# A change to a kernel

A Trainium2 kernel in raw Bass. Each change is traced through the code before it is run; then its result is given, and at the end why.

## The inputs

From the reference program:

~~~python
kernel_name = 'mk_decoder_postln_d1_seqx_r8_ea30e3'
~~~

The reference program's inputs, by name, type and shape:

~~~text
x: float32 [2, 256, 256]
ctx_2048: float32 [2, 512, 256]
mask_BxS2_ik0: int32 [2, 512]
L0_attn_W_in: float32 [256, 768]
L0_attn_b_in: float32 [768]
L0_attn_W_out: float32 [256, 256]
L0_attn_b_out: float32 [256]
L0_attn_gamma: float32 [256]
L0_attn_beta: float32 [256]
L0_xattn_Wq: float32 [256, 256]
L0_xattn_bq: float32 [256]
L0_xattn_Wk: float32 [256, 256]
L0_xattn_bk: float32 [256]
L0_xattn_Wv: float32 [256, 256]
L0_xattn_bv: float32 [256]
L0_xattn_Wo: float32 [256, 256]
L0_xattn_bo: float32 [256]
L0_xattn_ln_gamma: float32 [256]
L0_xattn_ln_beta: float32 [256]
L0_xattn_residual_scale: float32 []
L0_ffn_gate_w: float32 [704, 256]
L0_ffn_up_w: float32 [704, 256]
L0_ffn_down_w: float32 [256, 704]
L0_ffn_gate_s: float32 [704]
L0_ffn_up_s: float32 [704]
L0_ffn_down_s: float32 [256]
~~~

## The kernel

This version passes the check below. Parts that the changes do not touch are left out, as marked.

~~~python
from contextlib import ExitStack
import numpy as np
import concourse.bass as bass
from concourse import mybir
ALU = mybir.AluOpType
ACT = mybir.ActivationFunctionType
F32 = mybir.dt.float32
BF16 = mybir.dt.bfloat16
I32 = mybir.dt.int32
P = 128
B = 2
S = 256
T = 512
D = 256
ROT = D // 2
DC = D // P
TT = S // P
KT = T // P
NH = 16
HD = D // NH
HG = 4
NG = NH // HG
FC = 6
EPS = 1e-5
SCORE_SCALE = 1.0 / np.sqrt(HD)
E_LOW = float(np.exp(np.float32(-50.0)))
E_HIGH = float(np.exp(np.float32(50.0)))
MASKED = -3.0e38
STEPS = NG * KT
NE = 4
Q_PARTS = (0, 1, 2, 0, 1, 2, 0, 1)
K_PARTS = (0, 0, 0, 1, 1, 1, 2, 2)
C_GAMMA, C_BETA, C_BIN, C_BQ, C_BK, C_GS, C_US, C_RS = 0, 2, 4, 6, 8, 10, 16, 22
NCOL = 23
# ... lines 35 to 42 stand in the diff
        self.before = {}
        count = [0] * 8
        last = {}
        for name, banks in jobs:
# ... lines 47 to 53 left out
def after_weigh(b, s):
    jobs = []
    g = s // KT - 1
    if s % KT == 1 and g >= 0:
        jobs.append(("pvt", b, g))
    if s % KT == 3 and g == 1:
        jobs.append(("ctxt", b, 0))
    if b > 0:
        jobs += {1: [("pvt", b - 1, NG - 1)], 3: [("ctxt", b - 1, 1)], 5: [("delta", b - 1)],
                 13: [("x2t", b - 1)]}.get(s, [])
    return jobs
def plan():
    jobs = [
# ... lines 67 to 77 stand in the diff
        g = s // KT
        if s % KT == 0:
            jobs.append((("pv", b, g), [4 + g % 2]))
        for job in after_weigh(b, s):
            jobs.append((job, [7 if job[0] in ("delta", "x2t") else 6 + job[-1] % 2 if job[0] == "pvt" else 7]))
    jobs += [(("pvt", 1, NG - 1), [6]), (("gate", 0, 0), [0]), (("ctxt", 1, 1), [7]), (("up", 0, 0), [2]),
             (("delta", 1), [6]), (("gate", 0, 1), [1]), (("up", 0, 1), [3]),
             (("gate", 0, 2), [0]), (("up", 0, 2), [2]), (("down", 0, 0), [4]), (("x2t", 1), [7]),
             (("down", 0, 1), [5]),
             (("gate", 1, 0), [1]), (("up", 1, 0), [3]), (("gate", 1, 1), [0]), (("up", 1, 1), [2]),
             (("gate", 1, 2), [1]), (("up", 1, 2), [3]), (("down", 1, 0), [6]), (("down", 1, 1), [7])]
    return Plan(jobs), [name for name, _ in jobs]
PLAN, ORDER = plan()
def decoder_layer(nc, x, ctx_t, mask_cols, cols, rows, rope_cos, rope_sin, w_in, w_out,
                  wq_t, wk_t, wv_t, wo_t, gate_t, up_t, down_t, out):
    with ExitStack() as stack:
        def sb(name, shape, dt=F32):
            return stack.enter_context(nc.sbuf_tensor(name, shape, dt))
        def sem(name):
            return stack.enter_context(nc.semaphore(name))
        def per_batch(name):
            return [sem(f"{name}{b}") for b in range(B)]
        w_in_sb = sb("w_in_sb", [P, DC, 3 * D])
        w_out_sb = sb("w_out_sb", [P, DC, D])
        wq_sb = sb("wq_sb", [P, DC, D])
        wk_sb = sb("wk_sb", [P, DC, D])
        wv_sb = sb("wv_sb", [P, DC, D])
# ... lines 105 to 107 left out
        down_sb = sb("down_sb", [P, FC, D])
        col = sb("col", [P, NCOL])
        row = sb("row", [P, NROW])
# ... lines 111 to 120 left out
        mean_var = sb("mean_var", [P, B, TT, 2])
        var_eps = sb("var_eps", [P, B, TT])
        rstd = sb("rstd", [P, B, TT])
        rstd_rs = sb("rstd_rs", [P, B, TT])
# ... lines 125 to 136 left out
        x1 = sb("x1", [P, B * TT, D])
        x1b = sb("x1b", [P, B * TT, D])
        x1_t = sb("x1_t", [P, DC, B * S])
        ctx_sb = sb("ctx_sb", [P, DC, B * T])
        k_rest = sb("k_rest", [P, DC, T])
        k_part = [sb(f"k_part{i}", [P, DC, T], BF16) for i in range(3)]
        q_rest = sb("q_rest", [P, DC, S])
        q_part = [sb(f"q_part{i}", [P, DC, S], BF16) for i in range(3)]
        k_stack = sb("k_stack", [P, B, NH, T], BF16)
        q_stack = sb("q_stack", [P, B, NH, S], BF16)
# ... lines 147 to 152 left out
        delta = turned[:].rearrange("p t a r -> p t (a r)")
        x2 = x2b[:]
        x2_t = z_t[:]
        silu = k_rest[:].rearrange("p c (a s) -> p c a s", a=2)
        hidden = ctx_sb[:].rearrange("p c (f s) -> p (c f) s", s=S)[:, 0:FC]
        final = z[:]
        ps = stack.enter_context(nc.psum_tensor("ps", [P, 8, 512], F32))
        q_scratch = nc.dram_tensor("q_scratch", (B, 3, HD, NH, S), BF16, kind="Internal").ap()
        k_scratch = nc.dram_tensor("k_scratch", (B, 3, HD, NH, T), BF16, kind="Internal").ap()
        loaded = {n: sem(f"loaded_{n}") for n in
                  ("x0", "x1", "col", "row", "late_row", "cos", "sin", "mask", "ctx0", "ctx1", "wk", "wv", "w_kv", "w_q", "w_out",
                   "wq", "wo", "gate", "up", "down")}
        bank_filled = [sem(f"bank_filled{k}") for k in range(8)]
        bank_taken = [sem(f"bank_taken{k}") for k in range(8)]
        const_ready = sem("const_ready")
        ident_ready = sem("ident_ready")
        mask_ready = sem("mask_ready")
        res_ready = sem("res_ready")
        v_ones = sem("v_ones")
        var_ready = sem("var_ready")
        rstd_ready = sem("rstd_ready")
        dve_step = sem("dve_step")
        pool_step = sem("pool_step")
        z_ready = per_batch("z_ready")
        crossed_ready = per_batch("crossed_ready")
        prod_ready = per_batch("prod_ready")
        norms_ready, pair_ready = per_batch("norms_ready"), per_batch("pair_ready")
        x1_ready, x1b_ready, x2_ready = per_batch("x1_ready"), per_batch("x1b_ready"), per_batch("x2_ready")
        k1_ready, krest_ready = per_batch("k1_ready"), per_batch("krest_ready")
        k2_ready, k3_ready = per_batch("k2_ready"), per_batch("k3_ready")
        q1_ready, qrest_ready = per_batch("q1_ready"), per_batch("qrest_ready")
        q2_ready, q3_ready = per_batch("q2_ready"), per_batch("q3_ready")
        k_stored = [[sem(f"k_stored{b}{i}") for i in range(3)] for b in range(B)]
        q_stored = [[sem(f"q_stored{b}{i}") for i in range(3)] for b in range(B)]
# ... lines 187 to 192 stand in the diff
            banks, n = PLAN.at[job]
            return bank_filled[banks[0]], n
        def taken(*job):
            banks, n = PLAN.at[job]
            return bank_taken[banks[0]], n
        def bank(*job):
            return PLAN.at[job][0][0]
        def full(*job):
            return bank_filled[bank(*job)], 1
        def take(*job):
            return bank_taken[bank(*job)], 1
        def used(n):
            if n % KT == KT - 1:
                return filled("pv", *divmod(n // KT, NG))
            return weights_used, n - n // KT + 1
        def exp_of(b, s):
            return b * STEPS + s + 1
        block = stack.enter_context(nc.Block())
        @block.sync
        def _(sp):
            def by_chunk(a):
                return a.rearrange("(c p) n -> p c n", p=P)
            def batch(b, n):
                return slice(n * b, n * (b + 1))
            x_v = x.rearrange("(t p) d -> p t d", p=P)
            sp.dma_start(x_sb[:, batch(0, TT)], x_v[:, batch(0, TT)]).then_inc(loaded["x0"], 16)
            sp.dma_start(w_in_sb[:, :, D:], by_chunk(w_in)[:, :, D:]).then_inc(loaded["w_kv"], 16)
            sp.dma_start(x_sb[:, batch(1, TT)], x_v[:, batch(1, TT)]).then_inc(loaded["x1"], 16)
            sp.dma_start(row[:, 0:R_BV], rows[:, 0:R_BV].to_broadcast([P, R_BV])).then_inc(loaded["row"], 16)
            sp.dma_start(cos[:], rope_cos.rearrange("(t p) d -> p t d", p=P)).then_inc(loaded["cos"], 16)
            sp.dma_start(sin[:], rope_sin.rearrange("(t p) d -> p t d", p=P)).then_inc(loaded["sin"], 16)
            sp.dma_start(w_in_sb[:, :, 0:D], by_chunk(w_in)[:, :, 0:D]).then_inc(loaded["w_q"], 16)
            sp.dma_start(w_out_sb[:], by_chunk(w_out)).then_inc(loaded["w_out"], 16)
            sp.dma_start(wk_sb[:], by_chunk(wk_t)).then_inc(loaded["wk"], 16)
            sp.dma_start(ctx_sb[:, :, batch(0, T)], by_chunk(ctx_t)[:, :, batch(0, T)]).then_inc(loaded["ctx0"], 16)
            sp.dma_start(wq_sb[:], by_chunk(wq_t)).then_inc(loaded["wq"], 16)
            sp.dma_start(wv_sb[:], by_chunk(wv_t)).then_inc(loaded["wv"], 16)
            sp.dma_start(row[:, R_BV:], rows[:, R_BV:].to_broadcast([P, NROW - R_BV])).then_inc(loaded["late_row"], 16)
            sp.dma_start(ctx_sb[:, :, batch(1, T)], by_chunk(ctx_t)[:, :, batch(1, T)]).then_inc(loaded["ctx1"], 16)
            sp.dma_start(wo_sb[:], by_chunk(wo_t)).then_inc(loaded["wo"], 16)
            sp.dma_start(gate_sb[:], by_chunk(gate_t)).then_inc(loaded["gate"], 16)
            sp.dma_start(up_sb[:], by_chunk(up_t)).then_inc(loaded["up"], 16)
            sp.dma_start(down_sb[:], by_chunk(down_t)).then_inc(loaded["down"], 16)
            def store_part(scratch, part, i, b, stored_):
# ... lines 237 to 243 stand in the diff
                store_part(q_scratch, q_part, i, b, q_stored)
            def stack_k(b, i):
                n, blocks = K_PARTS.index(i), K_PARTS.count(i)
                sp.wait_ge(k_stored[b][i], 16)
                sp.dma_start(k_stack[HD * n:HD * (n + blocks), b].rearrange("p h t -> p (h t)"),
                             k_scratch[b, i].rearrange("d h t -> d (h t)").unsqueeze(0).to_broadcast(
                                 [blocks, HD, NH * T])).then_inc(k_stacked[b], 16)
# ... lines 251 to 274 stand in the diff
            sp.wait_ge(stored, 16 * B * TT)
        @block.gpsimd
        def _(pool):
            steps = [0]
            def link(ins):
                steps[0] += 1
                ins.then_inc(pool_step, 1)
                pool.wait_ge(pool_step, steps[0])
            nc.gpsimd.memset(power[:], -0.5).then_inc(const_ready, 1)
            link(nc.gpsimd.memset(ident[:], 0.0))
# ... lines 285 to 294 left out
            nc.gpsimd.memset(v_sb[:, 0:KT], 1.0).then_inc(v_ones, 1)
            def cross_terms(b):
                pool.wait_ge(loaded["sin"], 16)
                pool.wait_ge(*taken("kv", b, 0))
                pool.wait_ge(*taken("kv", b, 1))
                if b > 0:
                    pool.wait_ge(prod_ready[b - 1], 2)
                for odd in range(2):
                    for t in range(TT):
                        last = nc.gpsimd.tensor_tensor(
                            crossed[:, t, :, odd::2], kv[:, t, :, 1 - odd:ROT:2],
                            sin[:, t, odd::2].unsqueeze(1).to_broadcast([P, 2, ROT // 2]), ALU.mult)
                last.then_inc(crossed_ready[b], 1)
            def norms(b):
                pool.wait_ge(norms_ready[b], 2 * TT)
                link(nc.gpsimd.tensor_tensor(norm_inv[:, b], norm_sq[:, b], power[:, 0:4].rearrange("p (a c) -> p a c", a=2), ALU.pow))
                nc.gpsimd.tensor_tensor(pair_inv[:, b], norm_inv[:, b, :, 0], norm_inv[:, b, :, 1], ALU.mult).then_inc(pair_ready[b], 1)
# ... lines 312 to 315 left out
            nc.gpsimd.memset(v_sb[:, KT:2 * KT], 1.0).then_inc(v_ones, 1)
            inverse_root(0)
            inverse_root(1)
            pool.wait_ge(loaded["late_row"], 16)
            for b in range(B):
                pool.wait_ge(x1_ready[b], 2)
# ... lines 322 to 327 stand in the diff
                pool.wait_ge(var_ready, uses[0])
                link(nc.gpsimd.tensor_tensor(rstd[:, b, :], var_eps[:, b, :], power[:, 0:TT], ALU.pow))
                nc.gpsimd.tensor_tensor(rstd_rs[:, b, :], rstd[:, b, :],
                                        res2[:, 0:1].to_broadcast([P, TT]), ALU.mult).then_inc(rstd_ready, 1)
# ... lines 332 to 341 left out
        def _(act):
            act.dma_start(col[:], cols).then_inc(loaded["col"], 16)
            act.dma_start(mask_sb[:], mask_cols).then_inc(loaded["mask"], 16)
            def k_first(b, c):
                act.wait_ge(*filled("k", b, c))
                if b > 0:
# ... lines 348 to 359 stand in the diff
                    act.wait_ge(q_stored[b - 1][0], 16)
                for c in range(DC):
                    last = nc.scalar.activation(q_part[0][:, c, :], ps[:, bank("q", b), S * c:S * (c + 1)], ACT.Identity,
                                                bias=col[:, C_BQ + c:C_BQ + c + 1])
                last.then_inc(q1_ready[b], 1)
            def q_second(b):
                act.wait_ge(*taken("q", b))
                if b > 0:
                    act.wait_ge(q_stored[b - 1][1], 16)
                nc.scalar.activation(q_part[1][:], q_rest[:], ACT.Copy).then_inc(q2_ready[b], 1)
            def z_scale(b):
                act.wait_ge(*filled("zt", b))
                for c in range(DC):
                    last = nc.scalar.activation(z_t[:, c, S * b:S * (b + 1)], ps[:, bank("zt", b), S * c:S * (c + 1)],
                                                ACT.Identity, scale=col[:, C_GAMMA + c:C_GAMMA + c + 1],
                                                bias=col[:, C_BETA + c:C_BETA + c + 1])
                last.then_inc(*take("zt", b))
            def square_norms(b, t):
                if b > 0 and t == 0:
                    act.wait_ge(norms_ready[b - 1], 2 * TT)
                act.wait_ge(*taken("kv", b, t))
# ... lines 381 to 383 left out
            def copy_t(job, b, dst):
                act.wait_ge(*filled(job, b))
                nc.scalar.activation(dst[:, :, S * b:S * (b + 1)],
                                     ps[:, bank(job, b), :].rearrange("p (c s) -> p c s", c=DC), ACT.Copy).then_inc(*take(job, b))
            nc.scalar.preload_act_table(ACT.Exp)
            act.wait_ge(loaded["col"], 16)
            z_scale(0)
            square_norms(0, 0)
            z_scale(1)
            square_norms(0, 1)
# ... lines 394 to 410 stand in the diff
                    kt = s % KT
                    e = exp_of(b, s)
                    act.wait_ge(*filled("scores", b, s))
                    if e > NE:
                        act.wait_ge(*used(e - NE - 1))
                    k0 = bank("scores", b, s)
                    nc.scalar.activation(weights[:, (e - 1) % NE], ps[:, k0:k0 + 2, :].rearrange("p a (h s) -> p (a h) s", h=2),
                                         ACT.Exp, scale=SCORE_SCALE,
                                         bias=mask_bias[:, b * KT + kt:b * KT + kt + 1]).then_inc(*take("scores", b, s))
# ... lines 420 to 426 stand in the diff
                pair[0] += 1
                if pair[0] > 2:
                    before = pair[0] - 3
                    act.wait_ge(*taken("up", before // (FC // 2), before % (FC // 2)))
                for i in range(2):
                    last = nc.scalar.activation(silu[:, (pair[0] - 1) % 2, i, :], ps[:, bank("gate", b, m), S * i:S * (i + 1)], ACT.Silu,
                                         scale=col[:, C_GS + 2 * m + i:C_GS + 2 * m + i + 1])
                last.then_inc(*take("gate", b, m))
            for m in range(FC // 2):
                silus(0, m)
            copy_t("x2t", 1, x2_t)
            for m in range(FC // 2):
                silus(1, m)
        @block.vector
        def _(dve):
            steps = [0]
            def link(ins):
                steps[0] += 1
                ins.then_inc(dve_step, 1)
                dve.wait_ge(dve_step, steps[0])
            roots, root_of = [0], [0] * B
            def row_of(start, width=D):
                return row[:, start:start + width].unsqueeze(1).to_broadcast([P, TT, width])
            def moments(b, src, scale=None, eps=EPS, tiles=range(TT)):
                tiles = list(tiles)
                for t in tiles:
                    last = nc.vector.bn_stats(stats[:, b, t, :], src(t))
# ... lines 454 to 458 left out
                nc.vector.tensor_scalar(var_eps[:, b, a:z_], mean_var[:, b, a:z_, 1], 1.0 if scale is None else scale,
                                        eps, ALU.mult, ALU.add).then_inc(var_ready, 1)
                roots[0] += 1
                root_of[b] = roots[0]
            def normalise(b, src, dst, ready, factor=rstd, tiles=range(TT)):
                dve.wait_ge(rstd_ready, root_of[b])
                for t in tiles:
                    nc.vector.tensor_scalar(dst(t), src(t), mean_var[:, b, t, 0:1], factor[:, b, t:t + 1],
                                            ALU.subtract, ALU.mult).then_inc(ready, 1)
# ... lines 468 to 472 left out
            nc.vector.tensor_scalar(mask_bias[:], mask_sb[:], 0.5, MASKED, ALU.is_le, ALU.mult).then_inc(mask_ready, 1)
# ... lines 474 to 476 left out
            nc.vector.tensor_tensor(res2[:, 1:2], res2[:, 0:1], res2[:, 0:1], ALU.mult).then_inc(res_ready, 1)
            dve.wait_ge(loaded["row"], 16)
# ... lines 479 to 482 left out
            def kv_bias(b, t):
# ... lines 484 to 486 left out
                nc.vector.tensor_tensor(kv[:, t].rearrange("p a d -> p (a d)"), ps[:, bank("kv", b, t), :],
                                        row[:, R_BKV:R_BKV + 2 * D], ALU.add).then_inc(*take("kv", b, t))
            def cosine_terms(b):
                dve.wait_ge(*taken("kv", b, 0))
                dve.wait_ge(*taken("kv", b, 1))
# ... lines 492 to 494 left out
                nc.vector.tensor_tensor(kv_prod[:, b, :, ROT:], kv[:, :, 0, ROT:], kv[:, :, 1, ROT:], ALU.mult).then_inc(prod_ready[b], 1)
            def products(b):
# ... lines 497 to 499 left out
                nc.vector.tensor_tensor(kv_prod[:, b, :, 0:ROT], turned[:, :, 0, :], turned[:, :, 1, :], ALU.mult).then_inc(prod_ready[b], 1)
            def gate_queries(b):
                dve.wait_ge(*filled("a", b))
                nc.vector.tensor_scalar(gate_a[:, b, :], ps[:, bank("a", b), 0:DC], 0.5, 0.5,
                                        ALU.mult, ALU.add).then_inc(*take("a", b))
                dve.wait_ge(*taken("a", b))
                dve.wait_ge(*filled("aq", b))
                for c in range(DC):
                    last = nc.vector.tensor_scalar(aq_t[:, c, S * b:S * (b + 1)], ps[:, bank("aq", b), S * c:S * (c + 1)],
                                            col[:, C_BIN + c:C_BIN + c + 1], gate_a[:, b, c:c + 1],
                                            ALU.add, ALU.mult)
                last.then_inc(*take("aq", b))
            def v_bias(b, n):
                dve.wait_ge(*filled("v", b, n))
                dve.wait_ge(v_ones, b + 1)
                for i in range(2):
                    kt = b * KT + 2 * n + i
                    last = nc.vector.tensor_tensor(v_sb[:, kt, :, 0:HD],
                                            ps[:, bank("v", b, n), D * i:D * (i + 1)].rearrange("p (h d) -> p h d", d=HD),
                                            row[:, R_BV:R_BV + D].rearrange("p (h d) -> p h d", d=HD), ALU.add)
                last.then_inc(*take("v", b, n))
            def stream1_sum(b):
                h1 = x2b[:, TT * b:TT * (b + 1)]
                dve.wait_ge(*filled("y", b))
                nc.vector.tensor_tensor(h1, ps[:, bank("y", b), :].rearrange("p (t d) -> p t d", t=TT), h1,
                                        ALU.add).then_inc(*take("y", b))
                dve.wait_ge(*taken("y", b))
                moments(b, lambda t: x2b[:, TT * b + t, :])
            def stream1_norm(b):
                normalise(b, lambda t: x2b[:, TT * b + t, :], lambda t: x1[:, TT * b + t, :], x1_ready[b])
# ... lines 530 to 544 stand in the diff
                    dve.wait_ge(q3_ready[b - 1], 1)
                for c in range(DC):
                    last = nc.vector.scalar_tensor_tensor(out=q_rest[:, c], in0=ps[:, bank("q", b), S * c:S * (c + 1)],
                                                          scalar=col[:, C_BQ + c:C_BQ + c + 1], in1=q_part[0][:, c],
                                                          op0=ALU.add, op1=ALU.subtract)
                last.then_inc(*take("q", b))
            def q_third(b):
# ... lines 552 to 554 left out
                nc.vector.tensor_tensor(q_part[2][:], q_rest[:], q_part[1][:], ALU.subtract).then_inc(q3_ready[b], 1)
            dve.wait_ge(loaded["cos"], 16)
            kv_bias(0, 0)
            kv_bias(0, 1)
            cosine_terms(0)
# ... lines 560 to 588 stand in the diff
                if n >= 2:
                    dve.wait_ge(*filled("pvt", *divmod(n - 2, NG)))
                nc.vector.tensor_copy(pv_sb[:, n % 2, :], ps[:, bank("pv", b, g), 0:S]).then_inc(*take("pv", b, g))
            def normalise_ctx(b, g):
                dve.wait_ge(*filled("pvt", b, g))
                t_view = ps[:, bank("pvt", b, g), 0:TT * P].rearrange("p (t h r) -> p t h r", t=TT, r=32)
                link(nc.vector.reciprocal(total_inv[:], t_view[:, :, :, HD]))
                for t in range(TT):
                    last = nc.vector.tensor_tensor(
                        ctx_out[:, t, g * HG * HD:(g + 1) * HG * HD].rearrange("p (h d) -> p h d", d=HD),
                        t_view[:, t, :, 0:HD], total_inv[:, t].unsqueeze(2).to_broadcast([P, HG, HD]), ALU.mult)
                last.then_inc(*take("pvt", b, g))
            def take_ctx(b, c):
                dve.wait_ge(*filled("ctxt", b, c))
                if b > 0:
                    dve.wait_ge(*filled("delta", b - 1))
                nc.vector.tensor_copy(ctx_out_t[:, c, :], ps[:, bank("ctxt", b, c), 0:S]).then_inc(*take("ctxt", b, c))
            def stream2_norm(b):
                dve.wait_ge(*filled("delta", b))
                nc.vector.tensor_tensor(delta, ps[:, bank("delta", b), :].rearrange("p (t d) -> p t d", t=TT),
                                        row_of(R_BO), ALU.add).then_inc(*take("delta", b))
# ... lines 610 to 624 stand in the diff
                normalise(b, lambda t: delta[:, t, :], lambda t: x2[:, TT * b + t, :], x2_ready[b])
            dve.wait_ge(res_ready, 2)
            for b in range(B):
                for s in range(STEPS):
                    e = exp_of(b, s)
# ... lines 630 to 635 stand in the diff
                            take_pv(b, g)
                        elif b > 0:
                            take_pv(b - 1, NG - 1)
                    if g >= 0 and s % KT == 2:
                        normalise_ctx(b, g)
                    if s % KT == 0 and g == 2:
# ... lines 642 to 650 left out
                    if b > 0 and s == 10:
                        stream2_sum(b - 1)
# ... lines 653 to 659 left out
            def gated(b, m):
                dve.wait_ge(*filled("up", b, m))
                pair[0] += 1
                dve.wait_ge(*taken("gate", b, m))
                if b > 0:
                    dve.wait_ge(*filled("down", b - 1, TT - 1))
                for i in range(2):
                    last = nc.vector.scalar_tensor_tensor(out=hidden[:, 2 * m + i, :], in0=ps[:, bank("up", b, m), S * i:S * (i + 1)],
                                                   scalar=col[:, C_US + 2 * m + i:C_US + 2 * m + i + 1],
                                                   in1=silu[:, (pair[0] - 1) % 2, i, :], op0=ALU.mult,
                                                   op1=ALU.mult)
                last.then_inc(*take("up", b, m))
            def output(b, tiles):
                tiles = list(tiles)
# ... lines 674 to 685 stand in the diff
            gated(0, 0)
            stream2_norm(1)
            stream2_scale(1)
            stream2_sum(1)
# ... lines 690 to 694 left out
            for m in range(FC // 2):
# ... lines 696 to 699 left out
        def _(pe):
            done = []
            def begin(*job):
                assert ORDER[len(done)] == job, (ORDER[len(done)], job)
                done.append(job)
                for earlier in PLAN.before[job]:
                    pe.wait_ge(*taken(*earlier))
            def transposes(job, src, ready, need):
                begin(*job)
                pe.wait_ge(ready, need)
                for c in range(DC):
                    for t in range(TT):
                        last = nc.tensor.transpose(ps[:, bank(*job), S * c + P * t:S * c + P * (t + 1)],
                                                   src[:, TT * job[1] + t, P * c:P * (c + 1)], ident[:])
                last.then_inc(*full(*job))
# ... lines 715 to 735 left out
            def token_proj(job, w, src, offset):
                begin(*job)
                for t in range(TT):
                    for i in range(DC):
                        last = nc.tensor.matmul(ps[:, bank(*job), D * t:D * (t + 1)],
                                                src[:, i, offset + P * t:offset + P * (t + 1)], w[:, i, :],
                                                start=(i == 0), stop=(i == DC - 1))
                last.then_inc(*full(*job))
# ... lines 744 to 752 left out
            def y_proj(b):
                pe.wait_ge(*taken("aq", b))
                token_proj(("y", b), w_out_sb, aq_t, S * b)
            def q_proj(b):
                pe.wait_ge(*taken("x1t", b))
                feature_proj(("q", b), wq_sb, x1_t)
            pe.wait_ge(ident_ready, 1)
            for _ in range(WARM_UP):
                nc.tensor.transpose(ps[:, 7, 0:P], ident[:], ident[:])
            transposes(("zt", 0), z, z_ready[0], 2)
            pe.wait_ge(loaded["w_kv"], 16)
            pe.wait_ge(*taken("zt", 0))
# ... lines 765 to 769 left out
            pe.wait_ge(*taken("zt", 1))
# ... lines 771 to 781 left out
            transposes(("x1t", 0), x1, x1_ready[0], 2)
            y_proj(1)
            pe.wait_ge(loaded["wq"], 16)
            q_proj(0)
# ... lines 786 to 807 stand in the diff
                e = exp_of(b, s)
                if kt == 0:
                    begin("pv", b, g)
                pe.wait_ge(clipped, e)
                for j in range(HG):
                    last = nc.tensor.matmul(ps[32 * j:32 * (j + 1), bank("pv", b, g), 0:S],
                                            v_sb[:, b * KT + kt, g * HG + j, :], weights[:, (e - 1) % NE, j, :],
                                            start=(kt == 0), stop=(kt == KT - 1))
                last.then_inc(*(full("pv", b, g) if kt == KT - 1 else (weights_used, 1)))
            def transpose_pv(b, g):
                n = b * NG + g
                begin("pvt", b, g)
                pe.wait_ge(*taken("pv", b, g))
                for t in range(TT):
                    last = nc.tensor.transpose(ps[:, bank("pvt", b, g), P * t:P * (t + 1)],
                                               pv_sb[:, n % 2, P * t:P * (t + 1)], ident[:])
                last.then_inc(*full("pvt", b, g))
            def transpose_ctx(b, c):
                begin("ctxt", b, c)
                pe.wait_ge(*taken("pvt", b, 2 * c))
                pe.wait_ge(*taken("pvt", b, 2 * c + 1))
                for t in range(TT):
                    last = nc.tensor.transpose(ps[:, bank("ctxt", b, c), P * t:P * (t + 1)],
                                               ctx_out[:, t, P * c:P * (c + 1)], ident[:])
                last.then_inc(*full("ctxt", b, c))
            def out_proj(b):
# ... lines 834 to 848 stand in the diff
                for s in range(STEPS):
# ... lines 850 to 857 stand in the diff
                        follow[job[0]](*job[1:])
            transpose_pv(1, NG - 1)
            def inner(kind, w, b, m):
                begin(kind, b, m)
                for i in range(2):
                    f = 2 * m + i
                    for c in range(DC):
                        last = nc.tensor.matmul(ps[:, bank(kind, b, m), S * i:S * (i + 1)], w[:, c, P * f:P * (f + 1)],
                                                x2_t[:, c, S * b:S * (b + 1)], start=(c == 0), stop=(c == DC - 1))
                last.then_inc(*full(kind, b, m))
            def down(b, t):
                begin("down", b, t)
                for f in range(FC):
                    pe.wait_ge(*taken("up", b, f // 2))
                    last = nc.tensor.matmul(ps[:, bank("down", b, t), 0:D], hidden[:, f, P * t:P * (t + 1)],
                                            down_sb[:, f, :], start=(f == 0), stop=(f == FC - 1))
                last.then_inc(*full("down", b, t))
            pe.wait_ge(loaded["gate"], 16)
            pe.wait_ge(loaded["up"], 16)
            pe.wait_ge(*taken("x2t", 0))
            inner("gate", gate_sb, 0, 0)
            transpose_ctx(1, 1)
            inner("up", up_sb, 0, 0)
            out_proj(1)
            inner("gate", gate_sb, 0, 1)
# ... lines 883 to 889 stand in the diff
            pe.wait_ge(*taken("x2t", 1))
            for m in range(FC // 2):
                inner("gate", gate_sb, 1, m)
                inner("up", up_sb, 1, m)
            down(1, 0)
            down(1, 1)
def kernel(x, ctx_2048, mask_BxS2_ik0, L0_attn_W_in, L0_attn_b_in, L0_attn_W_out, L0_attn_b_out,
           L0_attn_gamma, L0_attn_beta, L0_xattn_Wq, L0_xattn_bq, L0_xattn_Wk, L0_xattn_bk, L0_xattn_Wv,
           L0_xattn_bv, L0_xattn_Wo, L0_xattn_bo, L0_xattn_ln_gamma, L0_xattn_ln_beta,
           L0_xattn_residual_scale, L0_ffn_gate_w, L0_ffn_up_w, L0_ffn_down_w, L0_ffn_gate_s,
           L0_ffn_up_s, L0_ffn_down_s):
    import concourse.bacc as bacc
    from concourse.bass_utils import run_bass_kernel_spmd
    f32 = np.float32
    def chunked(a):
        return np.asarray(a).reshape(-1, P).T
# ... lines 906 to 913 stand in the diff
        np.asarray(L0_attn_b_in)[D:], L0_attn_b_out, L0_xattn_bv, L0_xattn_bo, L0_xattn_ln_gamma,
        L0_xattn_ln_beta, L0_ffn_down_s)])[None]
    inv_freq = f32(1.0) / f32(10000.0) ** (np.arange(0, ROT, 2, dtype=f32) / f32(ROT))
    angle = np.repeat(np.arange(S, dtype=f32)[:, None] * inv_freq[None, :], 2, axis=1)
    sign = np.tile(np.array([-1.0, 1.0], f32), ROT // 2)
    arrays = {
        "x": np.asarray(x).reshape(B * S, D),
        "ctx_t": np.asarray(ctx_2048).reshape(B * T, D).T,
        "mask_cols": np.asarray(mask_BxS2_ik0).reshape(B * KT, P).T,
        "cols": cols,
        "rows": rows,
        "rope_cos": np.cos(angle).astype(f32),
# ... lines 926 to 933 stand in the diff
        "up_t": padded(L0_ffn_up_w).T,
        "down_t": padded(np.asarray(L0_ffn_down_w).T),
    }
    arrays = {name: np.ascontiguousarray(a) for name, a in arrays.items()}
    nc = bacc.Bacc("TRN2", target_bir_lowering=False, num_devices=1)
    args = [nc.dram_tensor(name, a.shape, mybir.dt.from_np(a.dtype), kind="ExternalInput").ap()
            for name, a in arrays.items()]
    out = nc.dram_tensor("out", (B * S, D), F32, kind="ExternalOutput").ap()
    decoder_layer(nc, *args, out)
    result = run_bass_kernel_spmd(nc, [arrays], core_ids=[0])
    return result.results[0]["out"].reshape(B, S, D)
~~~

## The check

Each version is built for the chip and then run in the instruction-level simulator with its race detector on. The run must end, and the outputs must be finite and agree with the reference within bounds. A version can fail by a data race, a semaphore race, a deadlock, NaN or inf, wrong values, a read of memory that it has not written, or a refusal by the build. The simulator fills memory that was never written with NaN and refuses most reads of bytes that still belong to an earlier tile.

## Change 1, to the kernel above

~~~diff
--- before.py
+++ after.py
@@ -35,8 +35,6 @@
 R_BKV, R_BOUT, R_BV, R_BO, R_LG, R_LB, R_DS = 0, 512, 768, 1024, 1280, 1536, 1792
 NROW = 2048
 WARM_UP = 26
-def head_slot(h):
-    return h % (NH // DC) * DC + h // (NH // DC)
 class Plan:
     def __init__(self, jobs):
         self.at = {}
@@ -67,11 +65,12 @@
         (("zt", 0), [0]), (("kv", 0, 0), [1]), (("kv", 0, 1), [2]), (("zt", 1), [3]), (("aq", 0), [4]),
         (("kv", 1, 0), [5]), (("kv", 1, 1), [6]), (("a", 0), [0]), (("aq", 1), [7]), (("y", 0), [1]),
         (("k", 0, 0), [2]), (("a", 1), [3]), (("k", 0, 1), [0]), (("x1t", 0), [5]), (("y", 1), [6]),
-        (("q", 0), [4]), (("v", 0, 0), [7]), (("v", 0, 1), [1]), (("x1t", 1), [3]), (("q", 1), [5]),
-        (("k", 1, 0), [2]), (("k", 1, 1), [0]), (("v", 1, 0), [6]), (("v", 1, 1), [7]),
+        (("q", 0), [4]), (("v", 0, 0), [7]), (("v", 0, 1), [1]), (("k", 1, 0), [2]), (("x1t", 1), [3]),
+        (("k", 1, 1), [0]), (("q", 1), [5]), (("v", 1, 0), [6]),
     ]
     steps = [(b, s) for b in range(B) for s in range(STEPS)]
     jobs += [(("scores",) + steps[n], [2 * (n % 2), 2 * (n % 2) + 1]) for n in range(2)]
+    jobs += [(("v", 1, 1), [7])]
     for n, (b, s) in enumerate(steps):
         if n + 2 < len(steps):
             jobs.append((("scores",) + steps[n + 2], [2 * (n % 2), 2 * (n % 2) + 1]))
@@ -187,6 +186,7 @@
         k_stacked, q_stacked = per_batch("k_stacked"), per_batch("q_stacked")
         clipped = sem("clipped")
         weights_used = sem("weights_used")
+        down_scaled = sem("down_scaled")
         final_ready = sem("final_ready")
         stored = sem("stored")
         def filled(*job):
@@ -237,7 +237,7 @@
                 sp.dma_start(scratch[b, i].rearrange("d (h c) t -> h d (c t)", c=DC),
                              part[i][:].rearrange("p c t -> p (c t)")).then_inc(stored_[b][i], 16)
             def store_k(b, i):
-                sp.wait_ge(*[(k1_ready[b], DC), (k2_ready[b], 1), (k3_ready[b], 1)][i])
+                sp.wait_ge([k1_ready, k2_ready, k3_ready][i][b], DC)
                 store_part(k_scratch, k_part, i, b, k_stored)
             def store_q(b, i):
                 sp.wait_ge([q1_ready, q2_ready, q3_ready][i][b], 1)
@@ -251,24 +251,29 @@
             def stack_q(b):
                 for i in range(3):
                     sp.wait_ge(q_stored[b][i], 16)
-                for n in range(0, len(Q_PARTS), 3):
-                    parts = Q_PARTS[n:n + 3]
-                    sp.dma_start(q_stack[HD * n:HD * (n + len(parts)), b].rearrange("p h t -> p (h t)"),
-                                 q_scratch[b, 0:len(parts)].rearrange("i d h t -> (i d) (h t)")).then_inc(q_stacked[b], 16)
-            for b in range(B):
-                for i in range(3):
-                    (store_k if b == 0 else store_q)(b, i)
-                if b == 0:
-                    stack_k(b, 0)
-                for i in range(3):
-                    (store_q if b == 0 else store_k)(b, i)
-                if b == 0:
-                    stack_k(b, 1)
-                    stack_k(b, 2)
-                stack_q(b)
-                if b > 0:
-                    for i in range(3):
-                        stack_k(b, i)
+                for h in (slice(0, HG), slice(HG, NH)):
+                    for rows, times, parts in ((slice(0, 6 * HD), 2, 3), (slice(6 * HD, P), 1, 2)):
+                        src = q_scratch[b, 0:parts, :, h].rearrange("i d h t -> (i d) (h t)")
+                        if times > 1:
+                            src = src.unsqueeze(0).to_broadcast([times, parts * HD, (h.stop - h.start) * S])
+                        sp.dma_start(q_stack[rows, b, h].rearrange("p h t -> p (h t)"), src).then_inc(q_stacked[b], 16)
+            store_k(0, 0)
+            store_k(0, 1)
+            stack_k(0, 0)
+            store_k(0, 2)
+            stack_k(0, 1)
+            store_q(0, 0)
+            store_q(0, 1)
+            store_q(0, 2)
+            stack_k(0, 2)
+            stack_q(0)
+            for i in range(3):
+                store_k(1, i)
+            for i in range(3):
+                store_q(1, i)
+            for i in range(3):
+                stack_k(1, i)
+            stack_q(1)
             for n in range(B * TT):
                 sp.wait_ge(final_ready, n + 1)
                 sp.dma_start(out[n * P:(n + 1) * P, :], final[:, n, :]).then_inc(stored, 16)
@@ -322,6 +327,9 @@
                 nc.gpsimd.tensor_tensor(x1b[:, TT * b:TT * (b + 1)], x1[:, TT * b:TT * (b + 1)],
                                         row[:, R_LB:R_LB + D].unsqueeze(1).to_broadcast([P, TT, D]),
                                         ALU.add).then_inc(x1b_ready[b], 1)
+            pool.wait_ge(loaded["down"], 16)
+            nc.gpsimd.tensor_tensor(down_sb[:], down_sb[:], row[:, R_DS:R_DS + D].unsqueeze(1).to_broadcast([P, FC, D]),
+                                    ALU.mult).then_inc(down_scaled, 1)
             pool.wait_ge(res_ready, 2)
             def after_cross(b):
                 uses[0] += 1
@@ -348,12 +356,11 @@
                     act.wait_ge(k_stored[b - 1][0], 16)
                 nc.scalar.activation(k_part[0][:, c, :], ps[:, bank("k", b, c), :], ACT.Identity,
                                      bias=col[:, C_BK + c:C_BK + c + 1]).then_inc(k1_ready[b], 1)
-            def k_second(b):
-                act.wait_ge(*taken("k", b, 0))
-                act.wait_ge(*taken("k", b, 1))
+            def k_second(b, c):
+                act.wait_ge(*taken("k", b, c))
                 if b > 0:
                     act.wait_ge(k_stored[b - 1][1], 16)
-                nc.scalar.activation(k_part[1][:], k_rest[:], ACT.Copy).then_inc(k2_ready[b], 1)
+                nc.scalar.activation(k_part[1][:, c], k_rest[:, c], ACT.Copy).then_inc(k2_ready[b], 1)
             def q_first(b):
                 act.wait_ge(*filled("q", b))
                 if b > 0:
@@ -394,17 +401,19 @@
             square_norms(1, 0)
             square_norms(1, 1)
             k_first(0, 0)
+            k_second(0, 0)
             k_first(0, 1)
             copy_t("x1t", 0, x1_t)
-            k_second(0)
+            k_second(0, 1)
             q_first(0)
             q_second(0)
+            k_first(1, 0)
+            k_second(1, 0)
             copy_t("x1t", 1, x1_t)
+            k_first(1, 1)
+            k_second(1, 1)
             q_first(1)
             q_second(1)
-            k_first(1, 0)
-            k_first(1, 1)
-            k_second(1)
             act.wait_ge(mask_ready, 1)
             for b in range(B):
                 for s in range(STEPS):
@@ -420,7 +429,7 @@
                     if b == 1 and s == STEPS - 1:
                         copy_t("x2t", 0, x2_t)
             nc.scalar.preload_act_table(ACT.Silu)
-            act.wait_ge(k3_ready[1], 1)
+            act.wait_ge(k3_ready[1], DC)
             pair = [0]
             def silus(b, m):
                 act.wait_ge(*filled("gate", b, m))
@@ -530,15 +539,15 @@
             def k_remainder(b, c):
                 dve.wait_ge(k1_ready[b], c + 1)
                 if b > 0:
-                    dve.wait_ge(k3_ready[b - 1], 1)
+                    dve.wait_ge(k3_ready[b - 1], c + 1)
                 nc.vector.scalar_tensor_tensor(out=k_rest[:, c], in0=ps[:, bank("k", b, c), :],
                                                scalar=col[:, C_BK + c:C_BK + c + 1], in1=k_part[0][:, c],
                                                op0=ALU.add, op1=ALU.subtract).then_inc(*take("k", b, c))
-            def k_third(b):
-                dve.wait_ge(k2_ready[b], 1)
+            def k_third(b, c):
+                dve.wait_ge(k2_ready[b], c + 1)
                 if b > 0:
                     dve.wait_ge(k_stored[b - 1][2], 16)
-                nc.vector.tensor_tensor(k_part[2][:], k_rest[:], k_part[1][:], ALU.subtract).then_inc(k3_ready[b], 1)
+                nc.vector.tensor_tensor(k_part[2][:, c], k_rest[:, c], k_part[1][:, c], ALU.subtract).then_inc(k3_ready[b], 1)
             def q_remainder(b):
                 dve.wait_ge(q1_ready[b], 1)
                 if b > 0:
@@ -560,29 +569,30 @@
             products(0)
             kv_bias(1, 0)
             kv_bias(1, 1)
+            gate_queries(0)
             cosine_terms(1)
-            gate_queries(0)
             products(1)
             stream1_sum(0)
+            k_remainder(0, 0)
             stream1_norm(0)
             gate_queries(1)
-            k_remainder(0, 0)
             k_remainder(0, 1)
+            k_third(0, 0)
             stream1_sum(1)
-            k_third(0)
+            k_third(0, 1)
             q_remainder(0)
             stream1_norm(1)
             q_third(0)
             dve.wait_ge(loaded["late_row"], 16)
             v_bias(0, 0)
             v_bias(0, 1)
+            k_remainder(1, 0)
+            k_third(1, 0)
+            k_remainder(1, 1)
+            k_third(1, 1)
             q_remainder(1)
             q_third(1)
-            k_remainder(1, 0)
-            k_remainder(1, 1)
             v_bias(1, 0)
-            k_third(1)
-            v_bias(1, 1)
             def take_pv(b, g):
                 n = b * NG + g
                 dve.wait_ge(*filled("pv", b, g))
@@ -610,15 +620,17 @@
                 dve.wait_ge(*taken("delta", b))
                 moments(b, lambda t: delta[:, t, :], scale=res2[:, 1:2])
             def stream2_scale(b):
+                for t in range(TT):
+                    last = nc.vector.scalar_tensor_tensor(out=delta[:, t, :], in0=delta[:, t, :], scalar=mean_var[:, b, t, 0:1],
+                                                          in1=row[:, R_LG:R_LG + D], op0=ALU.subtract, op1=ALU.mult)
+                link(last)
+            def stream2_sum(b):
                 dve.wait_ge(rstd_ready, root_of[b])
+                dve.wait_ge(x1b_ready[b], 1)
                 for t in range(TT):
-                    last = nc.vector.tensor_scalar(delta[:, t, :], delta[:, t, :], mean_var[:, b, t, 0:1], rstd_rs[:, b, t:t + 1],
-                                                   ALU.subtract, ALU.mult)
+                    last = nc.vector.scalar_tensor_tensor(out=delta[:, t, :], in0=delta[:, t, :], scalar=rstd_rs[:, b, t:t + 1],
+                                                          in1=x1b[:, TT * b + t], op0=ALU.mult, op1=ALU.add)
                 link(last)
-                link(nc.vector.tensor_tensor(delta, delta, row_of(R_LG), ALU.mult))
-            def stream2_sum(b):
-                dve.wait_ge(x1b_ready[b], 1)
-                link(nc.vector.tensor_tensor(delta, delta, x1b[:, TT * b:TT * (b + 1)], ALU.add))
             def stream2_moments(b):
                 moments(b, lambda t: delta[:, t, :])
             def stream2(b):
@@ -630,6 +642,8 @@
                     dve.wait_ge(*taken("scores", b, s))
                     w = weights[:, (e - 1) % NE].rearrange("p h s -> p (h s)")
                     nc.vector.tensor_scalar(w, w, E_HIGH, E_LOW, ALU.min, ALU.max).then_inc(clipped, 1)
+                    if b == 0 and s == 1:
+                        v_bias(1, 1)
                     g = s // KT - 1
                     if s % KT == 0:
                         if g >= 0:
@@ -674,12 +688,10 @@
                 dve.wait_ge(*((x2_ready[B - 1], TT) if b == 0 else (final_ready, TT * b)))
                 for t in tiles:
                     dve.wait_ge(*filled("down", b, t))
-                    nc.vector.tensor_tensor(delta[:, t, :], ps[:, bank("down", b, t), 0:D], row[:, R_DS:R_DS + D],
-                                            ALU.mult).then_inc(*take("down", b, t))
-                dve.wait_ge(*taken("down", b, tiles[-1]))
+                    nc.vector.tensor_tensor(delta[:, t, :], ps[:, bank("down", b, t), 0:D], x2[:, TT * b + t, :],
+                                            ALU.add).then_inc(*take("down", b, t))
                 for t in tiles:
-                    last = nc.vector.tensor_tensor(delta[:, t, :], delta[:, t, :], x2[:, TT * b + t, :], ALU.add)
-                link(last)
+                    dve.wait_ge(*taken("down", b, t))
                 moments(b, lambda t: delta[:, t, :], tiles=tiles)
                 normalise(b, lambda t: delta[:, t, :], lambda t: final[:, TT * b + t, :], final_ready, tiles=tiles)
             take_ctx(1, 1)
@@ -786,22 +798,26 @@
             pe.wait_ge(loaded["wv"], 16)
             token_proj(("v", 0, 0), wv_sb, ctx_sb, 0)
             token_proj(("v", 0, 1), wv_sb, ctx_sb, S)
-            transposes(("x1t", 1), x1, x1_ready[1], 2)
-            q_proj(1)
             pe.wait_ge(loaded["ctx1"], 16)
             k_proj(1, 0)
+            transposes(("x1t", 1), x1, x1_ready[1], 2)
             k_proj(1, 1)
+            q_proj(1)
             token_proj(("v", 1, 0), wv_sb, ctx_sb, T)
-            token_proj(("v", 1, 1), wv_sb, ctx_sb, T + S)
             def scores(b, s):
                 g, kt = divmod(s, KT)
                 begin("scores", b, s)
+                if s == 0:
+                    pe.wait_ge(k_stacked[b], 16 * 3)
+                    pe.wait_ge(q_stacked[b], 16 * 2)
+                if s == KT:
+                    pe.wait_ge(q_stacked[b], 16 * 4)
                 k0 = bank("scores", b, s)
                 for j in range(HG):
                     h = g * HG + j
                     last = nc.tensor.matmul(ps[:, k0 + j // 2, S * (j % 2):S * (j % 2 + 1)],
-                                            k_stack[:, b, head_slot(h), P * kt:P * (kt + 1)],
-                                            q_stack[:, b, head_slot(h), :], start=True, stop=True)
+                                            k_stack[:, b, h, P * kt:P * (kt + 1)],
+                                            q_stack[:, b, h, :], start=True, stop=True)
                 last.then_inc(*full("scores", b, s))
             def weigh(b, s):
                 g, kt = divmod(s, KT)
@@ -834,15 +850,12 @@
                 pe.wait_ge(*taken("ctxt", b, 0))
                 pe.wait_ge(*taken("ctxt", b, 1))
                 token_proj(("delta", b), wo_sb, ctx_out_t, 0)
-            def attention_ready(b):
-                pe.wait_ge(k_stacked[b], 16 * 3)
-                pe.wait_ge(q_stacked[b], 16 * 3)
             follow = {"pvt": transpose_pv, "ctxt": transpose_ctx, "delta": out_proj,
                       "x2t": lambda b: transposes(("x2t", b), x2, x2_ready[b], 2)}
             pe.wait_ge(loaded["wo"], 16)
-            attention_ready(0)
             scores(0, 0)
             scores(0, 1)
+            token_proj(("v", 1, 1), wv_sb, ctx_sb, T + S)
             for b in range(B):
                 pe.wait_ge(*taken("v", b, 0))
                 pe.wait_ge(*taken("v", b, 1))
@@ -850,8 +863,6 @@
                     if s + 2 < STEPS:
                         scores(b, s + 2)
                     elif b + 1 < B:
-                        if s + 2 == STEPS:
-                            attention_ready(b + 1)
                         scores(b + 1, s + 2 - STEPS)
                     weigh(b, s)
                     for job in after_weigh(b, s):
@@ -883,7 +894,7 @@
             inner("up", up_sb, 0, 1)
             inner("gate", gate_sb, 0, 2)
             inner("up", up_sb, 0, 2)
-            pe.wait_ge(loaded["down"], 16)
+            pe.wait_ge(down_scaled, 1)
             down(0, 0)
             transposes(("x2t", 1), x2, x2_ready[1], 2)
             down(0, 1)
@@ -906,8 +917,11 @@
     def padded(a):
         a = np.asarray(a)
         return np.concatenate([a, np.zeros((FC * P - a.shape[0],) + a.shape[1:], a.dtype)])
+    def heads_paired(a):
+        a = np.asarray(a)
+        return a.reshape(NH // DC, DC, HD, -1).transpose(1, 0, 2, 3).reshape(a.shape)
     cols = np.concatenate([chunked(L0_attn_gamma), chunked(L0_attn_beta), chunked(np.asarray(L0_attn_b_in)[:D]),
-                           chunked(L0_xattn_bq), chunked(L0_xattn_bk), chunked(padded(L0_ffn_gate_s)),
+                           chunked(heads_paired(L0_xattn_bq)), chunked(heads_paired(L0_xattn_bk)), chunked(padded(L0_ffn_gate_s)),
                            chunked(padded(L0_ffn_up_s)),
                            np.broadcast_to(np.asarray(L0_xattn_residual_scale), (P, 1))], axis=1)
     rows = np.concatenate([np.asarray(a) for a in (
@@ -926,8 +940,8 @@
         "rope_sin": (np.sin(angle) * sign).astype(f32),
         "w_in": np.asarray(L0_attn_W_in),
         "w_out": np.asarray(L0_attn_W_out),
-        "wq_t": np.asarray(L0_xattn_Wq).T,
-        "wk_t": np.asarray(L0_xattn_Wk).T,
+        "wq_t": heads_paired(L0_xattn_Wq).T,
+        "wk_t": heads_paired(L0_xattn_Wk).T,
         "wv_t": np.asarray(L0_xattn_Wv).T,
         "wo_t": np.asarray(L0_xattn_Wo).T,
         "gate_t": padded(L0_ffn_gate_w).T,
~~~

### Trace

1. The hunks in order.
 - `head_slot` is removed.
 - The plan moves `("k",1,0)`, `("x1t",1)`, `("k",1,1)`, `("q",1)`, and puts `("v",1,1)` on bank 7 after the first two scores.
 - Semaphore `down_scaled` is new.
 - `store_k` waits for `DC` on all three k semaphores.
 - `stack_q` issues four DMAs per batch, split over heads 0:4 and 4:16. SP's store and stack order changes.
 - Pool scales `down_sb` by `row[R_DS]`.
 - `k_second`, `k_third` and `k_remainder` work per chunk. ACT and DVE call orders change.
 - `stream2_scale` and `stream2_sum` become scalar_tensor_tensor. `v_bias(1,1)` moves to step 1 of the attention loop. `output` loses its multiply.
 - PE call order changes. `scores` takes over the stacked waits, with values 48, 32 and 64. `down` waits for `down_scaled`.
 - On the host, `heads_paired` permutes Wq, Wk, bq and bk.

2. Does the head order still match? `heads_paired` reshapes 256 rows to (8, 2, 16, -1) and transposes to [c][h][d], so chunk c, partition 16h+d holds true head 2h+c. `store_part` writes it through "d (h c) t", slot 2h+c. Slot equals head for h=0,c=0 (0), h=3,c=1 (7) and h=7,c=1 (15). Biases are permuted alike, and v stays in natural order, as `g * HG + j` reads it. The values match.

3. Plan against PE calls. Printed order is v00, v01, k10, x1t1, k11, q1, v10, scores(0,0), scores(0,1), v11, which is the new list order, so the `ORDER` assertion holds. Banks: scores(0,0) uses 0 and 1 after k11 and v01; scores(0,1) uses 2 and 3 after k10 and x1t1; v11 uses 7 after v00. Each predecessor is drained before the DVE attention loop, or in it by an earlier step.

4. Can v11 lock up? DVE reaches `v_bias(1, 1)` after the clip of s=1, which needs only exps of scores(0,0) and (0,1). PE issues v11 directly after those and before `weigh(0,0)`. The next bank 7 job is a pvt or ctxt well after step 1. `weigh(1,...)` stands behind `taken("v", b, 1)`. No cycle.

5. Chunked k buffers.
 - `k_second(b,c)` waits `taken("k",b,c)`, which `k_remainder` increments after writing `k_rest[:, c]`.
 - `k_third(b,c)` waits `k2_ready[b] >= c+1`, both increments coming in order from ACT.
 - For b=1, `k_remainder(1,c)` waits `k3_ready[0] >= c+1`, so `k_rest` and `k_part[1]` of batch 0 have been read.
 - Part reuse also waits for `k_stored[0][i]`, 16 from one DMA.
 - The final `silu` alias waits `k3_ready[1]` for 2, both chunks.

6. Do ACT, DVE, PE and SP form a cycle in the prologue? ACT's `k_second(0,0)` needs `k_remainder(0,0)`, placed after `stream1_sum(0)`, which needs y0; PE does y0 before k00. `k_third(0,1)` needs ACT past `copy_t("x1t",0)`, which needs `stream1_norm(0)`, earlier on DVE. `k_remainder(1,1)` needs `k_first(1,1)` behind `copy_t("x1t",1)`, fed by `stream1_norm(1)`, also earlier on DVE. SP stores all batch 0 parts before it waits for batch 1. No cycle shows.

7. `stack_q` shapes. The first kind writes rows 0:96 from 2 copies of 3x16 rows, giving parts 0,1,2,0,1,2; the second writes rows 96:128 with parts 0,1. That equals `Q_PARTS`. The broadcast has the form `stack_k` already uses. The loop name `rows` is local to `stack_q`, so the outer tensor is untouched.

8. `stack_q` counts. Trips: heads 0:4 rows 0:96, heads 0:4 rows 96:128, heads 4:16 rows 0:96, heads 4:16 rows 96:128. All four do `.then_inc(q_stacked[b], 16)` on the same semaphore, with no wait between them; the total is 64. The consumer at s == 0 is `pe.wait_ge(q_stacked[b], 16 * 2)`. Which increments can make 32? Each DMA's 16 is spread over engines finishing independently. The Trainium skill (DMA: Bandwidth & Descriptors) says that completion is not FIFO per issuing engine, and that DMAs in flight sharing a semaphore can fill a partial count for one another. DMAs 3 and 4 can supply part of the 32 while a piece of DMA 1 is still missing. `scores(0,0)` then reads `q_stack[:, b, 0:4]` too early.

9. Does another line close it? `k_stacked[b] >= 48` counts only k DMAs, all three of them. The `q_stored` waits come before the q stack DMAs. Nothing in SP waits on `q_stacked` after DMA 2. The removed `attention_ready` waited for 48 of 48, the full total. The wait for 64 at s == KT is full, but comes later. For b=1 the same 32 recurs. The suspicion stands.

10. `stream2_scale` drops the rstd wait and reads only `mean_var`, delta and row. `stream2_sum` waits for `rstd_ready` before using `rstd_rs`. Algebra: ((d-mean)*LG)*rstd_rs + x1b is unchanged. The wait inside `moments` on `mean_var` is in left-out lines.

11. Pool scaling: `loaded["down"]` and the earlier `late_row` wait cover both inputs, both in SBUF, so legal for Pool. PE waits `down_scaled` 1. Scaling columns before the contraction gives the same product. `output` reads one PSUM operand plus `x2`, then waits for `taken` for each tile.

12. The order, arithmetic and chunked waits appear sound. The q_stacked wait for 32 out of 64 in flight is the fault, met at `scores(0,0)`. It is an ambiguous semaphore wait first, with the early read of `q_stack` as its consequence. A semaphore race is the forecast.

Verdict before the run: it fails with a semaphore race (chance of passing: 9 in 100).

### Result

The version failed with a semaphore race.

~~~text
SemaphoreRace: PE (I-938) waits for semaphore $191 q_stacked0 >= 32, which can be met by SP (I-91) (incremented it to 16), SP (I-92) (incremented it to 32) and also by SP (I-93) (incremented it to 48), SP (I-94) (incremented it to 64): on hardware the wait may pass after either.
~~~

## Trying a fix

Step 8 already found it. PE (I-938) is the `16 * 2` wait on q_stacked0; SP I-91 and I-92 load heads 0:4, I-93 and I-94 heads 4:16. Each head group needs its own semaphore, waited to its full 32, in both batches.

~~~diff
--- before.py
+++ after.py
@@ -185,4 +185,5 @@
         q_stored = [[sem(f"q_stored{b}{i}") for i in range(3)] for b in range(B)]
         k_stacked, q_stacked = per_batch("k_stacked"), per_batch("q_stacked")
+        q_late_stacked = per_batch("q_late_stacked")
         clipped = sem("clipped")
         weights_used = sem("weights_used")
@@ -252,10 +253,10 @@
                 for i in range(3):
                     sp.wait_ge(q_stored[b][i], 16)
-                for h in (slice(0, HG), slice(HG, NH)):
+                for h, stacked in ((slice(0, HG), q_stacked[b]), (slice(HG, NH), q_late_stacked[b])):
                     for rows, times, parts in ((slice(0, 6 * HD), 2, 3), (slice(6 * HD, P), 1, 2)):
                         src = q_scratch[b, 0:parts, :, h].rearrange("i d h t -> (i d) (h t)")
                         if times > 1:
                             src = src.unsqueeze(0).to_broadcast([times, parts * HD, (h.stop - h.start) * S])
-                        sp.dma_start(q_stack[rows, b, h].rearrange("p h t -> p (h t)"), src).then_inc(q_stacked[b], 16)
+                        sp.dma_start(q_stack[rows, b, h].rearrange("p h t -> p (h t)"), src).then_inc(stacked, 16)
             store_k(0, 0)
             store_k(0, 1)
@@ -812,5 +813,5 @@
                     pe.wait_ge(q_stacked[b], 16 * 2)
                 if s == KT:
-                    pe.wait_ge(q_stacked[b], 16 * 4)
+                    pe.wait_ge(q_late_stacked[b], 16 * 2)
                 k0 = bank("scores", b, s)
                 for j in range(HG):
~~~

Two DMAs now feed each semaphore, and both waits ask for all 32, so no other increment can satisfy them. Heads 0:4 are complete before s == 0 and heads 4:16 before s == KT. Two semaphores are added, and no new wait enters SP, so no new cycle forms. The remaining risk is a second fault in the reordered prologue or in left-out lines, which the first message may have hidden; the trace found none. Chance of passing: 88 in 100.

The patched version passed the check.

The patch cures the fault: both waits now ask for everything their semaphore receives, in both batches. It adds no order between the DMAs and gives up nothing of the change, since heads 0:4 can still be read before heads 4:16 have landed. The passing run bears out that no second fault stood behind the first under this check; the patched version was not run on a chip.

## Why change 1 failed

The message shows that the wait for 32 can be met by increments that it does not count. The Trainium skill (DMA: Bandwidth & Descriptors) says why: DMAs in flight together on one semaphore can fill its count for one another. For DMAs in flight, an increment that the wait does not count is safe only when it is ordered after the wait or after the increments that the wait counts. The third and fourth DMA are ordered after neither. Before the change, `attention_ready` asked for `16 * 3` after three DMAs, the full total.

A chip could be harmed: the matmuls of `scores(b, 0)` read `q_stack[:, b, h, :]` for heads 0 to 3, possibly before those bytes land. Not run on a chip.

The trace in hindsight. The forecast was right. Steps 8 and 9 decided it. The patched version keeps the head pairing, the chunked k waits and the late `("v", 1, 1)`, so its pass bears out steps 2, 4, 5 and 6 for the check. Step 10 left the `mean_var` wait inside `moments` to lines not printed, and step 4 placed the next bank 7 job only as "well after step 1"; the plan gives it as `("pvt", 0, 1)` at s = 9.

To carry over. When one group of DMAs is split so that a consumer can start on the first part, check that every increment which a wait does not count is ordered after that wait or after the increments that it counts, and otherwise give each part its own semaphore; a partial count over DMAs in flight together does not say which of them landed.
